# A change to a kernel

A Trainium2 kernel in raw Bass. Each change is traced through the code before it is run; then its result is given, and at the end why.

## The inputs

From the reference program:

~~~python
kernel_name = 'mk_early_fusion_d1_tok_img1024_r4_e52a6f'
~~~

The reference program's inputs, by name, type and shape:

~~~text
x: float32 [32, 3, 64, 64]
txt: float32 [32, 128, 256]
L0_tok_W: float32 [256, 768]
L0_tok_b: float32 [256]
L0_tok_pos_emb: float32 [16, 256]
L0_attn_time_decay: float32 [256]
L0_attn_time_first: float32 [256]
L0_attn_time_mix: float32 [256]
L0_attn_Wk: float32 [256, 256]
L0_attn_Wv: float32 [256, 256]
L0_attn_Wr: float32 [256, 256]
L0_attn_Wo: float32 [256, 256]
L0_ffn_w_gate: float32 [768, 256]
L0_ffn_w_up: float32 [768, 256]
L0_ffn_w_down: float32 [256, 768]
~~~

## The kernel

This version passes the check below. Parts that the changes do not touch are left out, as marked.

~~~python
from contextlib import ExitStack
import concourse.bass as bass
from concourse import mybir
ALU = mybir.AluOpType
ACT = mybir.ActivationFunctionType
F32 = mybir.dt.float32
I16 = mybir.dt.int16
U16 = mybir.dt.uint16
I32 = mybir.dt.int32
F16 = mybir.dt.float16
AX = mybir.AxisListType
ABSMAX = bass.bass_isa.ReduceOp.max
P = 128
C = 256
CH = C // P
B = 32
NTXT = 128
NIMG = 16
T = NTXT + NIMG
TP = T + 1
PS = 16
CIN = 3
IMG = 64
PX = IMG // PS
KT = CIN * PS * PS // P
HID = 768
M = HID // P
BLK = 32
SEQS = 2
W = CH * SEQS * TP
HW = SEQS * TP
CT = SEQS * NTXT
NCH = B // SEQS
ICH = B * NIMG // CT
NALL = NCH + ICH
TOK = NALL * CT
FT = 2 * CT
NF = TOK // FT
NU = 2 * NF + 4
LN_EPS = 1e-5
K_EPS = 1e-16
WARM = (8, 8, 7, 7, 20)
EXP_CLAMP = 1.1420073898156842e26
QMAX = 32767.0
WMAX = 7.0
TINY = 1e-12
SIGQ = 65536.0
EXPONENT = 0x7F800000
HEAD = 2.0 ** -11
def fused_block(nc, x, txt, tok_w, tok_b, pos, tdecay, tfirst, tmix, wk, wv, wr, wo, wg, wu, wd, out):
    ctx = ExitStack()
    with ctx:
        def sb(name, shape, dt=F32):
            return ctx.enter_context(nc.sbuf_tensor(name, shape, dt))
        def sem(name):
            return ctx.enter_context(nc.semaphore(name))
        h2_dram = nc.dram_tensor("h2_scratch", [NALL, P, 2 * C], F32).ap()
        XQ = sb("XQ", [P, NALL * 2 * C])
        WT = sb("WT", [P, 3 * CH * HID])
        BIG = sb("BIG", [P, M * TOK])
        WORK = sb("WORK", [P, 10240])
        used = {"BIG": 0, "WORK": 0}
        def cut(where, size):
            region = BIG if where == "BIG" else WORK
            at = used[where]
            used[where] = at + size
            return region[:, at:at + size]
# ... lines 68 to 72 left out
        gate = BIG[:, :].rearrange("p (m t) -> p m t", m=M)
        projT = [cut("BIG", CH * C).rearrange("p (h o) -> p h o", h=CH) for _ in range(4)]
        x_rows = WORK[:, 0:KT * P * PX].rearrange("p (c i x k) -> p c x i k", c=CIN, i=PS, x=PX)
        x_patch = cut("BIG", KT * P * PX)
        xT = cut("BIG", KT * P * PX).rearrange("p (f t) -> p f t", f=KT)
        wtokT = cut("BIG", KT * C).rearrange("p (f o) -> p f o", f=KT)
        pos_bias = cut("BIG", PX * C).rearrange("p (x o) -> p x o", x=PX)
        raw_tok = cut("BIG", CH * KT * P)
        raw_attn_all = cut("BIG", 4 * CH * C)
        raw_attn = [raw_attn_all[:, k * CH * C:(k + 1) * CH * C] for k in range(4)]
        raw_ffn = [cut("BIG", CH * HID), WT[:, 2 * HID:4 * HID], WT[:, 4 * HID:6 * HID]]
        ximgT = cut("BIG", CH * B * NIMG).rearrange("p (h s n) -> p h s n", h=CH, n=NIMG)
        rimgT = cut("BIG", CH * B * NIMG).rearrange("p (h s n) -> p h s n", h=CH, n=NIMG)
        z = [raw_tok[:, k * W:(k + 1) * W] for k in range(2)]
        xm = [raw_attn_all[:, k * CH * SEQS * T:(k + 1) * CH * SEQS * T] for k in range(2)]
        u = [cut("BIG", W) for _ in range(2)]
        xn = [cut("WORK", 2 * C) for _ in range(2)]
        h2 = [cut("WORK", 2 * C) for _ in range(2)]
        x2 = [cut("WORK", 2 * C) for _ in range(2)]
        xp = [cut("WORK", W) for _ in range(2)]
        am = [cut("WORK", W) for _ in range(2)]
        ke = [cut("WORK", W) for _ in range(2)]
        kv = [cut("WORK", W) for _ in range(2)]
        Pn2 = cut("WORK", 2 * W)
        Pn = [Pn2[:, k * W:(k + 1) * W] for k in range(2)]
        wint = Pn2[:, 0:HID].bitcast(I16)
        Pd = [cut("WORK", W) for _ in range(2)]
        assert used["BIG"] <= M * TOK and used["WORK"] <= 10240, used
        def h2_of(i, p):
            return xn[1] if isinstance(i, int) and i == NALL - 1 else h2[p]
        def x2_of(i, p):
            return xn[0] if isinstance(i, int) and i == NALL - 1 else x2[p]
        xint = [xn[p].bitcast(I16) for p in range(2)]
        U = 3 * FT // 2
        gq = [WORK[:, k * U:(k + 1) * U].bitcast(I16).rearrange("p (m t) -> p m t", m=3) for k in range(2)]
        sq = [WORK[:, (2 + k) * U:(3 + k) * U].bitcast(U16).rearrange("p (m t) -> p m t", m=3) for k in range(2)]
        sg = [WORK[:, (4 + 2 * k) * U:(6 + 2 * k) * U].rearrange("p (m t) -> p m t", m=3) for k in range(2)]
        up_kept = WORK[:, 8 * U:8 * U + M * FT].rearrange("p (m t) -> p m t", m=M)
        g2q, uq = gq, [s.bitcast(I16) for s in sq]
        OU = M * CT // 2
        oq = [WORK[:, k * OU:(k + 1) * OU].bitcast(I16).rearrange("p (m t) -> p m t", m=M) for k in range(2)]
        res = [WORK[:, 2 * OU + k * 2 * C:2 * OU + (k + 1) * 2 * C] for k in range(2)]
        op = [[XQ[:, (2 * k + n) * OU:(2 * k + n + 1) * OU].bitcast(F16).rearrange("p (m t) -> p m t", m=M)
               for n in range(2)] for k in range(2)]
        h2r = [XQ[:, 4 * OU + k * 2 * C:4 * OU + (k + 1) * 2 * C] for k in range(2)]
        ident = sb("ident", [P, P])
        sel = sb("sel", [PX + 1, P])
        chan = sb("chan", [P, 3, CH])
        decay = sb("decay", [P, CH])
        dec1 = sb("dec1", [P, CH])
        first = sb("first", [P, CH])
        omt = sb("omt", [P, CH])
        epsc = sb("epsc", [P, 1])
        mhalf = sb("mhalf", [P, 4])
        lneps = sb("lneps", [P, 4])
        scratch = sb("scratch", [P, 1])
        warm = sb("warm", [P, 1])
        st = [sb(f"st{k}", [P, 4, 6]) for k in range(3)]
        mv = [sb(f"mv{k}", [P, 4, 2]) for k in range(3)]
        rs = [sb(f"rs{k}", [P, 4]) for k in range(3)]
        nm = [sb(f"nm{k}", [P, 4]) for k in range(3)]
        mn = [sb(f"mn{k}", [P, 4]) for k in range(3)]
        ve = [sb(f"ve{k}", [P, 4]) for k in range(3)]
        xmax = sb("xmax", [P, NALL])
        gmax = sb("gmax", [P, 5, NU])
        amax = sb("amax", [P, 8])
        top = sb("top", [P, 4])
        top_q = sb("top_q", [P, 1], I16)
        top_s = sb("top_s", [P, 1], U16)
        tot = sb("tot", [P, 8])
# ... lines 143 to 150 left out
        PSUM = ctx.enter_context(nc.psum_tensor("PSUM", [P, 8, 512], F32))
        KB, VB, RB, TEXT_T, TEXT_O = PSUM[:, 0:2, 0:SEQS * T], PSUM[:, 2:4, 0:SEQS * T], PSUM[:, 4:6, 0:SEQS * T], 6, 7
        def t_bank(i):
            return 2 + i - NCH if isinstance(i, int) and i >= NCH else TEXT_T
        def o_bank(i):
            return i - NCH if isinstance(i, int) and i >= NCH else TEXT_O
        S = {}
# ... lines 158 to 168 left out
        block = ctx.enter_context(nc.Block())
        def loop(eng, count, body):
            body(0)
            with eng.Fori(1, count) as j:
                body(j)
        def units(j, before=0):
            n = 2 * j + before
            return [(n, 0, 0, 3), (n + 1, 1, 3, 6)]
        def first_units():
            return [(0, 0, 0, 1), (1, 1, 1, 2), (2, 0, 2, 3), (3, 1, 3, 6)]
        def last_units(j, before=0):
            n = 2 * j + before
            return [(n, 0, 0, 3), (n + 1, 1, 3, 4), (n + 2, 0, 4, 5), (n + 3, 1, 5, 6)]
        SCALARS = ("x_step", "x_recip", "gate_unit", "gate_step", "gate_recip", "gate_factor",
                   "up_unit", "g2_unit", "up_step", "g2_step", "up_factor", "g2_factor",
                   "o_unit", "o_step", "o_factor", "out_step")
        def col(name, n=1):
            k = SCALARS.index(name)
            return sc[:, k:k + n]
        def later(j):
            return not (isinstance(j, int) and j == 0)
# ... lines 190 to 213 left out
        JOBS = prep_jobs()
        NJ = len(JOBS)
        NTOKW = KT // 2
        NTOKJ = NTOKW + KT
        NATTJ = NTOKJ + 4
        NLATE = NATTJ + M // 2
        def prep_bank(n):
            return n % 4 if n < NLATE else (6, 7, 0, 1, 2, 3)[n - NLATE]
        def bank_view(n):
            return PSUM[:, prep_bank(n), :].rearrange("p (a b) -> p a b", a=2)
        @block.sync
        def _(sp):
# ... lines 226 to 228 left out
            for c in range(CIN):
                sp.dma_start(WORK[:, c * PS * IMG:(c + 1) * PS * IMG], xv[c]).then_inc(S[f"ximg_in{c}"], 16)
            sp.dma_start(pos_bias[0:PX], pos.rearrange("(y x) o -> y x o", x=PX)).then_inc(S["pos_in"], 16)
            sp.dma_start(pos_bias[PX:PX + 1], tok_b[None, None, :].to_broadcast([1, PX, C])).then_inc(S["pos_in"], 16)
            for n, wsrc in enumerate((wk, wv, wr, wo)):
                sp.dma_start(raw_attn[n].rearrange("p (h f) -> p h f", h=CH),
                             wsrc.rearrange("(h p) f -> p h f", p=P)).then_inc(S["attn_in"], 16)
            tv = txt.rearrange("(n s) t c -> n t s c", s=SEQS)
            def load_txt(j):
                for p in range(2):
                    if later(j):
                        sp.wait_ge(S[f"txt_in{p}"], 16 * j)
                    sp.dma_start(XQ[:, bass.ds((2 * j + p) * 2 * C, 2 * C)].rearrange("p (s c) -> p s c", s=SEQS),
                                 tv[bass.ds(2 * j + p, 1)].rearrange("n t s c -> (n t) s c")).then_inc(S[f"txt_in{p}"], 16)
            load_txt(0)
            for n, (wsrc, parts) in enumerate(((wg, M), (wu, M), (wd, CH))):
# ... lines 245 to 278 left out
        def _(pool):
# ... lines 280 to 295 left out
            def norm_rows(k, a, b, names, i):
                s_ve, s_rs, s_nm = (S[n] for n in names)
                nc.gpsimd.tensor_tensor(ve[k][:, a:b], mv[k][:, a:b, 1], lneps[:, a:b], ALU.add).then_inc(s_ve, 1)
                pool.wait_ge(s_ve, 2 * i + 1)
                nc.gpsimd.tensor_tensor(rs[k][:, a:b], ve[k][:, a:b], mhalf[:, a:b], ALU.pow).then_inc(s_rs, 1)
                nc.gpsimd.tensor_scalar(mn[k][:, a:b], mv[k][:, a:b, 0], -1.0, None, ALU.mult).then_inc(s_ve, 1)
                pool.wait_ge(s_ve, 2 * i + 2)
                pool.wait_ge(s_rs, i + 1)
                nc.gpsimd.tensor_tensor(nm[k][:, a:b], mn[k][:, a:b], rs[k][:, a:b], ALU.mult).then_inc(s_nm, 1)
            def norm(e, p, s1=True, s4=True):
                if s1:
                    pool.wait_ge(S["mv1"], e + 1)
                    if not (isinstance(e, int) and e < 2):
                        pool.wait_ge(S["xn1"], SEQS * (e - 1))
                if s4:
                    pool.wait_ge(S["mv2"], e - 3)
                    if not (isinstance(e, int) and e < 6):
                        pool.wait_ge(S["x2_ready"], SEQS * (e - 5))
                norm_rows(p, 0 if s1 else SEQS, 2 * SEQS if s4 else SEQS, ("ve", "rs", "nm"), e)
            def img_columns(i, p):
                if not (isinstance(i, int) and i < 2):
                    pool.wait_ge(S["xm_ready"], i - 1)
                nc.gpsimd.tensor_copy(
                    xp[p].rearrange("p (h s t) -> p h s t", h=CH, t=TP)[:, :, :, 1:1 + NIMG],
                    ximgT[:, :, bass.ds(SEQS * i, SEQS), :]).then_inc(S["xp_img"], 1)
            def mix(i, p):
                pool.wait_ge(S["am_ready"], CH * (i + 1))
                pool.wait_ge(S["ax_ready"], CH * (i + 1))
                m = xm[p].rearrange("p (g t) -> p g t", t=T)
                nc.gpsimd.tensor_tensor(m, m, am[p].rearrange("p (g t) -> p g t", t=TP)[:, :, 0:T], ALU.add).then_inc(S["xm_ready"], 1)
            def denominator(i, p):
                pool.wait_ge(S["z_ready"], CH * (i + 1))
                pool.wait_ge(S["pd"], i + 1)
                nc.gpsimd.tensor_tensor(z[p][:, 0:W - 1], z[p][:, 0:W - 1], Pd[p][:, 0:W - 1], ALU.add).then_inc(S["den"], 1)
            def numerator(i, p, between=None):
                pool.wait_ge(S["fk"], CH * (i + 1))
                nc.gpsimd.tensor_tensor(Pn[p][:, 0:W - 1], Pn[p][:, 0:W - 1], kv[p][:, 1:W], ALU.add).then_inc(S["wkv"], 1)
                if between:
                    between()
                pool.wait_ge(S["wkv"], i + 1)
                pool.wait_ge(S["u_ready"], i + 1)
                nc.gpsimd.tensor_tensor(Pn[p][:, 0:W - 1], Pn[p][:, 0:W - 1], u[p][:, 1:W], ALU.mult).then_inc(S["num"], 1)
            def keep_img(i, p):
                pool.wait_ge(S["rw"], i + 1)
                nc.gpsimd.tensor_copy(rimgT[:, :, bass.ds(SEQS * i, SEQS), :],
                                      Pn[p].rearrange("p (h s t) -> p h s t", h=CH, t=TP)[:, :, :, 0:NIMG]
                                      ).then_inc(S["rimg"], 1)
            def step(i, p, s4=True, a2=True, a3=True):
                if s4:
                    keep_img(i - 1, 1 - p)
                denominator(i, p)
                numerator(i, p)
                norm(i + 3, 1 - p, s1=a3, s4=s4)
                if a2:
                    mix(i + 2, p)
                if a3:
                    img_columns(i + 3, 1 - p)
            def weight_total(n):
                pool.wait_ge(S["wloc"], n + 1)
                nc.gpsimd.partition_all_reduce(wtot[:, n:n + 1], wloc[:, n:n + 1], P, ABSMAX).then_inc(S["wtot"], 1)
# ... lines 356 to 384 left out
            def total(n, a, b):
                pool.wait_ge(S["loc"], n + 1)
                nc.gpsimd.partition_all_reduce(tot[:, a:b], amax[:, a:b], P, ABSMAX).then_inc(S["tot"], 1)
# ... lines 388 to 393 left out
        def _(pe):
            pe.wait_ge(S["ident"], 2)
            def prep(a, b):
                for n in range(a, b):
                    srcs, dst, src_sem, val = JOBS[n]
                    pe.wait_ge(S[src_sem], val)
                    before = n - 4
                    if before >= NATTJ:
                        pe.wait_ge(S["prep_lo"], before - NATTJ + 1)
                    elif before >= 0:
                        pe.wait_ge(S["prep_e"], before + 1)
                    for k, s in enumerate(srcs):
                        last = nc.tensor.transpose(PSUM[:, prep_bank(n), k * P:(k + 1) * P], s, ident[:])
                    last.then_inc(S["prep_t"], 1)
            def tok(f):
                pe.wait_ge(S["prep_e"], NTOKW + f + 1)
                for g in range(PX):
                    nc.tensor.matmul(PSUM[:, 4 + g, 0:C], xT[:, f, g * P:(g + 1) * P], wtokT[:, f, :],
                                     start=(f == 0), stop=False)
            def tok_pos():
                pe.wait_ge(S["pos_in"], 32)
                pe.wait_ge(S["sel"], 2)
                for g in range(PX):
                    nc.tensor.matmul(PSUM[:, 4 + g, 0:C], sel[:], pos_bias[0:PX + 1, g, :],
                                     start=False, stop=True).then_inc(S["tok_psum"], 1)
            def transpose_chunk(src, done, bank=TEXT_T):
                for h in range(CH):
                    for s in range(SEQS):
                        at = (h * SEQS + s) * P
                        last = nc.tensor.transpose(PSUM[:, bank, at:at + P], src[:, s * C + h * P:s * C + (h + 1) * P], ident[:])
                last.then_inc(done, 1)
            def t1(i, p):
                pe.wait_ge(S["xn1"], SEQS * (i + 1))
                if not (isinstance(i, int) and i < 5):
                    pe.wait_ge(S["xq_ready"], i - 4)
                elif i > 0:
                    pe.wait_ge(S["xp_txt"], i)
                transpose_chunk(xn[p], S["t1"])
# ... lines 432 to 444 left out
            def add_h(bank, i, s):
                return nc.tensor.matmul(PSUM[:, bank, s * C:(s + 1) * C], ident[:], XQ[:, bass.ds(i * 2 * C + s * C, C)],
                                        start=False, stop=True)
            def wo_txt(i, p):
                pe.wait_ge(S["rw"], i + 1)
                if not (isinstance(i, int) and i == 0):
                    pe.wait_ge(S["h2_ready"], i)
                r = Pn[p].rearrange("p (h s t) -> p h s t", h=CH, t=TP)
                for s in range(SEQS):
                    for ih in range(CH):
                        nc.tensor.matmul(PSUM[:, TEXT_O, s * C:(s + 1) * C], r[:, ih, s, NIMG:T], projT[3][:, ih, :],
                                         start=(ih == 0), stop=False)
                    last = add_h(TEXT_O, i, s)
                last.then_inc(S["o_psum"], 1)
            def wo_img(k):
                pe.wait_ge(S["rimg"], NCH)
                r = rimgT.rearrange("p h s (y x) -> p h x (s y)", x=PX)
                for s in range(SEQS):
                    for ih in range(CH):
                        last = nc.tensor.matmul(PSUM[:, o_bank(NCH + k), s * C:(s + 1) * C],
                                                r[:, ih, k * SEQS + s, :], projT[3][:, ih, :],
                                                start=(ih == 0), stop=False)
                    last = add_h(o_bank(NCH + k), NCH + k, s)
                last.then_inc(S["o_psum"], 1)
            def t2(i, p, xp_count):
                pe.wait_ge(S["x2_ready"], SEQS * (i + 1))
                pe.wait_ge(S["xp_txt"], xp_count)
                if not (isinstance(i, int) and (i == 0 or i >= NCH)):
                    pe.wait_ge(S["xq_ready"], i)
                transpose_chunk(x2_of(i, p), S["t2"], t_bank(i))
            def step(i, p, s4=True, s5=True, nxt=True, text=True):
# ... lines 476 to 485 left out
                if nxt:
                    kvr(i + 1, 1 - p, (2,))
            def warm_up(count):
                for _ in range(count):
                    nc.tensor.matmul(PSUM[:, TEXT_O, 0:P], ident[:], ident[:], start=True, stop=True)
# ... lines 491 to 533 left out
            PAIRS = [(0, 0), (0, 1), (1, 0)]
            def product(j, wT, done, freed):
                for m in range(M):
                    freed(j, m)
                    for ih in range(CH):
                        for k, (a, b) in enumerate(PAIRS):
                            last = nc.tensor.matmul(PSUM[:, m, :], wT[a][:, ih, m * P:(m + 1) * P],
                                                    xq[:, bass.ds(j, 1), 2 * b:2 * b + 2, ih, :].rearrange("p j r t -> p (j r) t"),
                                                    start=(ih == 0 and k == 0), stop=(ih == CH - 1 and k == len(PAIRS) - 1))
                    last.then_inc(done, 1)
            def gate_free(j, m):
                if later(j):
                    pe.wait_ge(S["g_sb"], M * j - M + m + 1)
            def gate_step(j):
                pe.wait_ge(S["xh"], j + 1)
                pe.wait_ge(S["xl"], j + 1)
                product(j, wgT, S["g_psum"], gate_free)
# ... lines 551 to 563 left out
            def up_max_free(j, m):
                if later(j):
                    if m % 3 == 0:
                        pe.wait_ge(S["u_max"], 2 * j - 1 + m // 3)
                elif m < 4:
                    pe.wait_ge(S["prep_lo"], NLATE + 3 + m - NATTJ)
                else:
                    pe.wait_ge(S["g_sb"], M * (NF - 1) + m + 1)
            loop(pe, NF, lambda j: product(j, wuT, S["u_psum"], up_max_free))
            def up_free(j, m):
                if not later(j):
                    pe.wait_ge(S["u_kept"], m + 1)
                elif isinstance(j, int) and j == 1:
                    pe.wait_ge(S["uq_ready"], min(m, 3) + 1)
                elif isinstance(j, int) and m % 3 == 0:
                    pe.wait_ge(S["uq_ready"], 5 + m // 3)
                elif m % 3 == 0:
                    pe.wait_ge(S["uq_ready"], 2 * j + 3 + m // 3)
# ... lines 582 to 585 left out
            def down_step(j, halves=False):
                for p in range(2):
                    if later(j):
                        pe.wait_ge(S["res_ready"], 2 * j - 1 + p)
                    for s in range(SEQS):
                        if s == 0 or halves and p == 0:
                            count = s + 1 if halves and p == 0 else 2 * j + p + 2
                            pe.wait_ge(S["oh_ready"], count)
                            pe.wait_ge(S["ol_ready"], count)
                        for m in range(M):
                            for k, (b, a) in enumerate(PAIRS):
# ... lines 597 to 607 left out
        def _(act):
# ... lines 609 to 616 left out
            nc.scalar.activation(first[:], chan[:, 1, :], ACT.Exp).then_inc(S["decay_first"], 1)
            nc.scalar.activation(omt[:], chan[:, 2, :], ACT.Copy, bias=1.0, scale=-1.0).then_inc(S["omt_ready"], 1)
            act.wait_ge(S["decay_e"], 1)
            nc.scalar.activation(decay[:], dec1[:], ACT.Exp, scale=-1.0).then_inc(S["decay_n"], 1)
            def prep(a, b):
                for n in range(a, b):
                    dst = JOBS[n][1]
                    act.wait_ge(S["prep_t"], n + 1)
                    if NTOKW <= n < NTOKJ:
                        nc.scalar.copy(dst, PSUM[:, prep_bank(n), :]).then_inc(S["prep_e"], 1)
                    elif n < NATTJ:
                        nc.scalar.copy(dst, bank_view(n)).then_inc(S["prep_e"], 1)
                    else:
                        nc.scalar.copy(dst[0], bank_view(n)).then_inc(S["prep_hi"], 1)
            def normalise(dst, src, k, first_col, e, s_out):
                act.wait_ge(S["nm"], e + 1)
                for s in range(SEQS):
                    c = first_col + s
                    nc.scalar.activation(dst[:, s * C:(s + 1) * C], src(s), ACT.Identity, bias=nm[k][:, c:c + 1],
                                         scale=rs[k][:, c:c + 1]).then_inc(s_out, 1)
            def a1(i, p):
                if not (isinstance(i, int) and i < 2):
                    act.wait_ge(S["t1"], i - 1)
                normalise(xn[p], lambda s: XQ[:, bass.ds(i * 2 * C + s * C, C)], p, 0, i, S["xn1"])
            def a2x(i, p):
                act.wait_ge(S["t1"], i + 1)
                if not (isinstance(i, int) and i < 2):
                    act.wait_ge(S["xm_ready"], i - 1)
                cols = xp[p].rearrange("p (h s t) -> p h s t", h=CH, t=TP)
                nc.scalar.copy(cols[:, :, :, 1 + NIMG:TP],
                               PSUM[:, TEXT_T, :].rearrange("p (h s t) -> p h s t", h=CH, t=NTXT)).then_inc(S["xp_txt"], 1)
            def a2m(i, p):
                cols = xp[p].rearrange("p (h s t) -> p h s t", h=CH, t=TP)
                act.wait_ge(S["xp_txt"], i + 1)
                act.wait_ge(S["xp_img"], i + 1)
                for h in range(CH):
                    nc.scalar.activation(am[p][:, h * HW:(h + 1) * HW], xp[p][:, h * HW:(h + 1) * HW], ACT.Copy,
                                         scale=omt[:, h:h + 1]).then_inc(S["am_ready"], 1)
                if not (isinstance(i, int) and i < 2):
                    act.wait_ge(S["r_psum"], i - 1)
                for h in range(CH):
                    nc.scalar.activation(xm[p][:, h * SEQS * T:(h + 1) * SEQS * T].rearrange("p (s t) -> p s t", t=T),
                                         cols[:, h, :, 1:TP], ACT.Copy, scale=chan[:, 2, h:h + 1]).then_inc(S["ax_ready"], 1)
            def a3f(i, p):
                act.wait_ge(S["pn"], i + 1)
                for h in range(CH):
                    nc.scalar.activation(kv[p][:, h * HW:(h + 1) * HW], kv[p][:, h * HW:(h + 1) * HW], ACT.Copy,
                                         scale=first[:, h:h + 1]).then_inc(S["fk"], 1)
            def a3k(i, p):
                act.wait_ge(S["k_psum"], i + 1)
                if not (isinstance(i, int) and i < 2):
                    act.wait_ge(S["pd"], i - 1)
                    act.wait_ge(S["z_ready"], CH * (i - 1))
                cols = ke[p].rearrange("p (h s t) -> p h s t", h=CH, t=TP)
                nc.scalar.activation(cols[:, :, :, 1:TP], KB.rearrange("p h (s t) -> p h s t", t=T), ACT.Exp).then_inc(S["exp_k"], 1)
            def a3r(i, p):
                act.wait_ge(S["r_psum"], i + 1)
                if not (isinstance(i, int) and i < 2):
                    act.wait_ge(S["num"], i - 1)
                cols = u[p].rearrange("p (h s t) -> p h s t", h=CH, t=TP)
                nc.scalar.activation(cols[:, :, :, 1:TP], RB.rearrange("p h (s t) -> p h s t", t=T), ACT.Tanh,
                                     scale=0.5).then_inc(S["tanh_r"], 1)
                act.wait_ge(S["tanh_r"], i + 1)
                nc.scalar.activation(u[p], u[p], ACT.Copy, scale=0.5, bias=0.5).then_inc(S["u_ready"], 1)
            def a3z(i, p):
                act.wait_ge(S["ke_min"], i + 1)
                if not (isinstance(i, int) and i < 2):
                    act.wait_ge(S["rw"], i - 1)
                for h in range(CH):
                    n = HW if h < CH - 1 else HW - 1
                    nc.scalar.activation(z[p][:, h * HW:h * HW + n], ke[p][:, h * HW + 1:h * HW + 1 + n], ACT.Identity,
                                         bias=epsc[:], scale=first[:, h:h + 1]).then_inc(S["z_ready"], 1)
            def a4h(i, p, j):
                act.wait_ge(S["o_psum"], i + 1)
                if isinstance(i, int) and i < 2:
                    act.wait_ge(S["img_t"], i + 1)
                elif not (isinstance(i, int) and i == NALL - 1):
                    act.wait_ge(S["st2"], SEQS * (i - 1))
                    act.wait_ge(S["x2_ready"], SEQS * (i - 1))
                    act.wait_ge(S[f"h2_out{p}"], 16 * j)
                nc.scalar.copy(h2_of(i, p), PSUM[:, o_bank(i), :]).then_inc(S["h2_ready"], 1)
            def a4(i, p):
                act.wait_ge(S["h2_ready"], i + 1)
                if not (isinstance(i, int) and (i < 2 or i == NALL - 1)):
                    act.wait_ge(S["t2"], i - 1)
                    act.wait_ge(S["x2_max"], i - 1)
                normalise(x2_of(i, p), lambda s: h2_of(i, p)[:, s * C:(s + 1) * C], p, SEQS, i + 4, S["x2_ready"])
            def a5(i, p):
                act.wait_ge(S["t2"], i + 1)
                nc.scalar.copy(XQ[:, bass.ds(i * 2 * C, 2 * C)], PSUM[:, t_bank(i), :]).then_inc(S["xq_ready"], 1)
            def step(i, p, j, s4=True, s5=True, nxt=True, text=True):
                a3z(i, p)
# ... lines 709 to 729 left out
            for g in range(PX):
                nc.scalar.activation(h2[g // 2][:, (g % 2) * C:(g % 2 + 1) * C], PSUM[:, 4 + g, 0:C], ACT.Identity,
                                     bias=nm[2][:, g:g + 1], scale=rs[2][:, g:g + 1]).then_inc(S["img_xn"], 1)
            prep(NATTJ, NLATE)
            for k in range(ICH):
# ... lines 735 to 760 left out
            a4(NCH - 1, 1)
            a4h(NCH + 1, 1, NCH // 2)
            for k in range(NCH, NALL):
                a5(k - 1, (k - 1) % 2)
                a4(k, k % 2)
            a5(NALL - 1, 1)
            act.wait_ge(S["x_scale"], 1)
            act.wait_ge(S["xq_ready"], NALL)
            def x_integers(j, p):
                if not (isinstance(j, int) and j < 2):
                    act.wait_ge(S["xl"], j - 1)
                nc.scalar.activation(xint[p], XQ[:, bass.ds(j * 4 * C, 4 * C)], ACT.Copy, scale=col("x_recip")).then_inc(S["xi"], 1)
            x_integers(0, 0)
            act.wait_ge(S["h2_out1"], 16 * (NALL // 2))
            x_integers(1, 1)
            def gate_copies(j, ahead=None):
                for m in range(M):
                    act.wait_ge(S["g_psum"], M * j + m + 1)
                    nc.scalar.copy(gate[:, m, bass.ds(j * FT, FT)], PSUM[:, m, :]).then_inc(S["g_sb"], 1)
                    if m == 1 and ahead is not None:
                        x_integers(j + 2, ahead)
            with act.Fori(0, (NF - 3) // 2) as k:
                for p in range(2):
                    gate_copies(2 * k + p, p)
            gate_copies(NF - 3, 0)
            gate_copies(NF - 2)
            gate_copies(NF - 1)
            for n in (NLATE, NLATE + 3):
                act.wait_ge(S["prep_t"], n + 3)
                prep(n, n + 3)
            def gate_integers(n, p, a, b, j, count, from_dve=None):
                if not (isinstance(n, int) and n < 2):
                    act.wait_ge(S["g2_ready"], n - 1)
                q, g, r = gq[p][:, 0:b - a], sg[p][:, 0:b - a], sq[p][:, 0:b - a]
                if from_dve is not None:
                    act.wait_ge(S["gq_dve"], from_dve)
                else:
                    nc.scalar.activation(q, gate[:, a:b, bass.ds(j * FT, FT)], ACT.Copy,
                                         scale=col("gate_factor")).then_inc(S["gq_ready"], 1)
                    act.wait_ge(S["gq_ready"], count)
                nc.scalar.activation(g, q, ACT.Sigmoid, scale=col("gate_step")).then_inc(S["sg_ready"], 1)
                act.wait_ge(S["sg_ready"], n + 1)
                nc.scalar.activation(r, g, ACT.Copy, scale=SIGQ).then_inc(S["sq_ready"], 1)
            nc.scalar.activation(warm[:], epsc[:], ACT.Sigmoid)
            act.wait_ge(S["scal"], 1)
            for p in range(2):
                act.wait_ge(S[f"h2_out{p}"], 16 * (NALL // 2))
            for unit in first_units():
                gate_integers(*unit, 0, unit[0] + 1)
            def odd_and_even(k):
                for j, own in ((2 * k + 1, (1, None)), (2 * k + 2, (2, 3))):
                    for unit, o in zip(units(j, 2), own):
                        gate_integers(*unit, j, 4 + 3 * k + (o or 0), None if o else k + 1)
            with act.Fori(0, (NF - 3) // 2) as k:
                odd_and_even(k)
            kl = (NF - 3) // 2
            first_half, second_half = units(NF - 2, 2)
            gate_integers(*first_half, NF - 2, 4 + 3 * kl + 1)
            gate_integers(*second_half, NF - 2, None, kl + 1)
            for n, p, a, b in units(NF - 1, 2):
                gate_integers(n, p, a, b, NF - 1, 4 + 3 * kl + 2 + p)
                for m in range(a, b):
                    act.wait_ge(S["u_psum"], M * (NF - 1) + m + 1)
                    nc.scalar.copy(up_kept[:, m, :], PSUM[:, m, :]).then_inc(S["u_kept"], 1)
                if p == 0:
                    act.wait_ge(S["g_top"], 1)
                    nc.scalar.activation(top_q[:], top[:, 0:1], ACT.Copy, scale=col("gate_factor")).then_inc(S["top"], 1)
                    act.wait_ge(S["top"], 1)
                    nc.scalar.activation(top[:, 1:2], top_q[:], ACT.Sigmoid, scale=col("gate_step")).then_inc(S["top"], 1)
                    act.wait_ge(S["top"], 2)
                    nc.scalar.activation(top_s[:], top[:, 1:2], ACT.Copy, scale=SIGQ).then_inc(S["top"], 1)
            def factors(n, p, a, b, j, up):
                if not (isinstance(n, int) and n < 2):
                    act.wait_ge(S["o_ready"], n - 1)
                nc.scalar.activation(g2q[p][:, 0:b - a], gate[:, a:b, bass.ds(j * FT, FT)], ACT.Copy,
                                     scale=col("g2_factor")).then_inc(S["g2q_ready"], 1)
                if up is PSUM:
                    act.wait_ge(S["d_psum"], M * j + b)
                nc.scalar.activation(uq[p][:, 0:b - a], up[:, a:b, :], ACT.Copy,
                                     scale=col("up_factor")).then_inc(S["uq_ready"], 1)
            act.wait_ge(S["scal"], 2)
            for unit in first_units():
                factors(*unit, 0, PSUM)
            for unit in units(0, 4):
                factors(*unit, 1, PSUM)
            for unit in units(1, 4):
                factors(*unit, NF - 1, up_kept)
            with act.Fori(2, NF - 2) as j:
                for unit in units(j, 4):
                    factors(*unit, j, PSUM)
            for unit in last_units(NF - 2, 4):
                factors(*unit, NF - 2, PSUM)
            def product_integers(j):
                for p in range(2):
                    n = 2 * j + p
                    if later(j):
                        act.wait_ge(S["ol_ready"], n)
                    if later(j) or p:
                        nc.scalar.activation(oq[p], gate[:, :, bass.ds(n * CT, CT)], ACT.Copy,
                                             scale=col("o_factor")).then_inc(S["oq_ready"], 1)
                        continue
                    for s in range(SEQS):
                        nc.scalar.activation(oq[p][:, :, s * P:(s + 1) * P], gate[:, :, s * P:(s + 1) * P], ACT.Copy,
                                             scale=col("o_factor")).then_inc(S["oq_ready"], 1)
            act.wait_ge(S["scal"], 3)
            loop(act, NALL // 2, product_integers)
        @block.vector
        def _(dve):
            links = [0]
            def link(ins):
                links[0] += 1
                ins.then_inc(S["chain"], 1)
                dve.wait_ge(S["chain"], links[0])
# ... lines 874 to 877 left out
            def weight_steps(n):
                dve.wait_ge(S[f"ffn_in{n}"], 16)
                wb = raw_ffn[n].rearrange("p (k b) -> p k b", b=BLK)
                link(nc.vector.tensor_reduce(bmax[:, n, :], wb, AX.X, ALU.max, apply_absolute_value=True))
                link(nc.vector.tensor_scalar(bmax[:, n, :], bmax[:, n, :], 1.0 / WMAX, TINY, ALU.mult, ALU.max))
                nc.vector.tensor_reduce(wloc[:, n:n + 1], bmax[:, n, :], AX.X, ALU.max).then_inc(S["wloc"], 1)
                link(nc.vector.reciprocal(brec[:, n, :], bmax[:, n, :]))
            def weight_units(n):
                a, b = n, n + 1
                dve.wait_ge(S["wtot"], n + 1)
                link(nc.vector.tensor_scalar(wpow[:, a:b].bitcast(I32), wtot[:, a:b].bitcast(I32), EXPONENT, None, ALU.bitwise_and))
                link(nc.vector.tensor_scalar(wunit[:, a:b], wpow[:, a:b], HEAD, None, ALU.mult))
                link(nc.vector.reciprocal(wfac[:, a:b], wunit[:, a:b]))
            def weight_values(n):
                wb = raw_ffn[n].rearrange("p (k b) -> p k b", b=BLK)
                wi = wint.rearrange("p (k b) -> p k b", b=BLK)
                link(nc.vector.tensor_tensor(wi, wb, brec[:, n, :].unsqueeze(2).to_broadcast([P, CH * HID // BLK, BLK]), ALU.mult))
                link(nc.vector.tensor_scalar(bmax[:, n, :], bmax[:, n, :], wfac[:, n:n + 1], None, ALU.mult))
                link(nc.vector.tensor_scalar(wi, wi, WMAX, -WMAX - 1.0, ALU.min, ALU.max))
                nc.vector.tensor_tensor(wb, wi, bmax[:, n, :].unsqueeze(2).to_broadcast([P, CH * HID // BLK, BLK]),
                                        ALU.mult).then_inc(S["wdeq"], 1)
            def weight_low(a, b):
                for n in range(a, b):
                    dve.wait_ge(S["prep_hi"], n - NATTJ + 1)
                    nc.vector.tensor_tensor(JOBS[n][1][1], bank_view(n), JOBS[n][1][0], ALU.subtract).then_inc(S["prep_lo"], 1)
            def stats(k, src, first_row, s_st, s_mv, i):
                for s in range(SEQS):
                    nc.vector.bn_stats(st[k][:, first_row + s, :], src(s)).then_inc(s_st, 1)
                dve.wait_ge(s_st, SEQS * (i + 1))
                nc.vector.memset(scratch[:], 0.0)
                for s in range(SEQS):
                    ins = nc.vector.bn_aggr(mv[k][:, first_row + s, :], st[k][:, first_row + s, :])
                ins.then_inc(s_mv, 1)
            def s1(i, p, j):
                dve.wait_ge(S[f"txt_in{p}"], 16 * (j + 1))
                if not (isinstance(i, int) and i < 2):
                    dve.wait_ge(S["nm"], i - 1)
                stats(p, lambda s: XQ[:, bass.ds(i * 2 * C + s * C, C)], 0, S["st1"], S["mv1"], i)
            def s3a(i, p):
                dve.wait_ge(S["exp_k"], i + 1)
                nc.vector.tensor_scalar(ke[p], ke[p], EXP_CLAMP, None, ALU.min).then_inc(S["ke_min"], 1)
                dve.wait_ge(S["ke_min"], i + 1)
                dve.wait_ge(S["v_psum"], i + 1)
# ... lines 921 to 933 left out
            def s3b(i, p):
                dve.wait_ge(S["den"], i + 1)
                nc.vector.reciprocal(z[p][:, 0:W - 1], z[p][:, 0:W - 1]).then_inc(S["rec"], 1)
                dve.wait_ge(S["rec"], i + 1)
                dve.wait_ge(S["num"], i + 1)
                nc.vector.tensor_tensor(Pn[p][:, 0:W - 1], Pn[p][:, 0:W - 1], z[p][:, 0:W - 1], ALU.mult).then_inc(S["rw"], 1)
            def s4a(i, p):
                dve.wait_ge(S["h2_ready"], i + 1)
                if not (isinstance(i, int) and i < 2):
                    dve.wait_ge(S["nm"], i + 3)
                stats(p, lambda s: h2_of(i, p)[:, s * C:(s + 1) * C], SEQS, S["st2"], S["mv2"], i)
            def s4b(i, p):
                dve.wait_ge(S["x2_ready"], SEQS * (i + 1))
                nc.vector.tensor_reduce(xmax[:, bass.ds(i, 1)], x2_of(i, p), AX.X, ALU.max, apply_absolute_value=True).then_inc(S["x2_max"], 1)
            def step(i, p, j, s4=True, a3=True):
                s3a(i, p)
                if a3:
                    s1(i + 3, 1 - p, j + 1 + p)
                if not (isinstance(i, int) and i < 3):
                    s4b(i - 3, 1 - p)
                if s4:
                    s4a(i - 1, 1 - p)
                s3b(i, p)
# ... lines 957 to 1004 left out
            dve.wait_ge(S["x2_max"], NALL)
            def largest(n, rows, meanwhile=None):
                for k, src in rows:
                    ins = nc.vector.tensor_reduce(amax[:, k:k + 1], src, AX.X, ALU.max)
                ins.then_inc(S["loc"], 1)
                if meanwhile:
                    meanwhile()
                dve.wait_ge(S["tot"], n + 1)
            def step_sizes(what, k, n=1):
                step, unit, factor = (col(what + w, n) for w in ("_step", "_unit", "_factor"))
                link(nc.vector.tensor_tensor(step, tot[:, k:k + n], unit, ALU.mult))
                link(nc.vector.tensor_scalar(step, step, 1.0 / QMAX, TINY, ALU.mult, ALU.max))
                link(nc.vector.reciprocal(factor, step))
                nc.vector.tensor_tensor(factor, factor, unit, ALU.mult).then_inc(S["scal"], 1)
            largest(0, ((0, xmax[:]),))
            link(nc.vector.tensor_scalar(col("x_step"), tot[:, 0:1], 1.0 / QMAX, TINY, ALU.mult, ALU.max))
            nc.vector.reciprocal(col("x_recip"), col("x_step")).then_inc(S["x_scale"], 1)
            parts_of_x = XQ[:, :].bitcast(F16).rearrange("p (j r t) -> p j r t", j=NF, r=2)
            def x_parts(j, p):
                dve.wait_ge(S["xi"], j + 1)
                hi = parts_of_x[:, bass.ds(j, 1), 0].rearrange("p j t -> p (j t)")
                lo = parts_of_x[:, bass.ds(j, 1), 1].rearrange("p j t -> p (j t)")
                nc.vector.tensor_copy(hi, xint[p]).then_inc(S["xh"], 1)
                dve.wait_ge(S["xh"], j + 1)
                nc.vector.tensor_tensor(lo, xint[p], hi, ALU.subtract).then_inc(S["xl"], 1)
# ... lines 1030 to 1033 left out
            link(nc.vector.tensor_tensor(col("gate_unit"), col("x_step"), wunit[:, 0:1], ALU.mult))
            link(nc.vector.tensor_tensor(col("up_unit"), col("x_step"), wunit[:, 1:2], ALU.mult))
            def gate_max(n, p, a, b, j):
                dve.wait_ge(S["g_sb"], M * j + b)
                nc.vector.tensor_reduce(gmax[:, 0, bass.ds(n, 1)], gate[:, a:b, bass.ds(j * FT, FT)],
                                        AX.XY, ALU.max, apply_absolute_value=True).then_inc(S["g_max"], 1)
            def gate_top(n, p, a, b, j):
                nc.vector.tensor_reduce(gmax[:, 4, bass.ds(n, 1)], gate[:, a:b, bass.ds(j * FT, FT)],
                                        AX.XY, ALU.max).then_inc(S["g_tops"], 1)
            with dve.Fori(0, (NF - 3) // 2) as k:
                for p in range(2):
                    j = 2 * k + p
                    x_parts(j + 2, p)
                    for unit in units(j):
                        gate_max(*unit, j)
                        gate_top(*unit, j)
            x_parts(NF - 1, 0)
            for unit in units(NF - 3):
                gate_max(*unit, NF - 3)
                gate_top(*unit, NF - 3)
            for unit in units(NF - 2):
                gate_max(*unit, NF - 2)
            for unit in last_units(NF - 1):
                gate_max(*unit, NF - 1)
            dve.wait_ge(S["g_max"], 2 * NF + 2)
            largest(1, ((1, gmax[:, 0, 0:2 * NF + 2]),), lambda: weight_low(NLATE, NLATE + 3))
            step_sizes("gate", 1)
            dve.wait_ge(S["scal"], 1)
            link(nc.vector.tensor_scalar(col("g2_unit"), col("gate_step"), 1.0 / SIGQ, None, ALU.mult))
            weight_low(NLATE + 3, NJ)
            def up_max(j, p, up):
                nc.vector.tensor_reduce(gmax[:, 1, bass.ds(2 * j + p, 1)], up[:, 3 * p:3 * p + 3, :], AX.XY, ALU.max,
                                        apply_absolute_value=True).then_inc(S["u_max"], 1)
            def gate_times_sigmoid(n, p, a, b, j):
                dve.wait_ge(S["sq_ready"], n + 1)
                nc.vector.tensor_tensor_reduce(gate[:, a:b, j * FT:(j + 1) * FT], gq[p][:, 0:b - a], sq[p][:, 0:b - a],
                                               -1.0, 0.0, ALU.mult, ALU.max, gmax[:, 2, n:n + 1]).then_inc(S["g2_ready"], 1)
            def integers_ahead(n, p, a, b, j):
                dve.wait_ge(S["g2_ready"], n - 1)
                nc.vector.tensor_scalar(gq[p][:, 0:b - a], gate[:, a:b, j * FT:(j + 1) * FT], col("gate_factor"),
                                        None, ALU.mult).then_inc(S["gq_dve"], 1)
            for unit in units(NF - 2):
                gate_top(*unit, NF - 2)
            for n, p, a, b in first_units():
                gate_times_sigmoid(n, p, a, b, 0)
                if n < 2:
                    gate_top(*units(NF - 1)[n], NF - 1)
                if b % 3 == 0:
                    dve.wait_ge(S["u_psum"], b)
                    up_max(0, p if b == 6 else 0, PSUM)
            integers_ahead(*units(1, 2)[1], 1)
            for j in range(1, NF - 1):
                for n, p, a, b in units(j, 2):
                    gate_times_sigmoid(n, p, a, b, j)
                    dve.wait_ge(S["u_psum"], M * j + b)
                    up_max(j, p, PSUM)
                if j % 2 == 0:
                    integers_ahead(*units(j + 1, 2)[1], j + 1)
            first_half, second_half = units(NF - 1, 2)
            dve.wait_ge(S["g_tops"], 2 * NF)
            nc.vector.tensor_reduce(top[:, 0:1], gmax[:, 4, 0:2 * NF], AX.X, ALU.max).then_inc(S["g_top"], 1)
            gate_times_sigmoid(*first_half, NF - 1)
            dve.wait_ge(S["u_kept"], 3)
            up_max(NF - 1, 0, up_kept)
            dve.wait_ge(S["top"], 3)
            link(nc.vector.tensor_tensor(top[:, 2:3], top_q[:], top_s[:], ALU.mult))
            gate_times_sigmoid(*second_half, NF - 1)
            dve.wait_ge(S["u_kept"], 6)
            up_max(NF - 1, 1, up_kept)
            dve.wait_ge(S["u_max"], 2 * NF)
            dve.wait_ge(S["g2_ready"], 2 * NF + 2)
            link(nc.vector.tensor_reduce(top[:, 3:4], gmax[:, 2, 0:2 * NF + 2], AX.X, ALU.max))
            largest(2, ((2, gmax[:, 1, 0:2 * NF]), (3, top[:, 2:4])))
# ... lines 1107 to 1109 left out
            def gate_times_up(n, p, a, b, j):
                dve.wait_ge(S["g2q_ready"], n + 1)
                dve.wait_ge(S["uq_ready"], n + 1)
                nc.vector.tensor_tensor(gate[:, a:b, bass.ds(j * FT, FT)], g2q[p][:, 0:b - a], uq[p][:, 0:b - a],
                                        ALU.mult).then_inc(S["o_ready"], 1)
            def o_max(n, p, a, b, j):
                dve.wait_ge(S["o_ready"], n + 1)
                nc.vector.tensor_reduce(gmax[:, 3, bass.ds(n, 1)], gate[:, a:b, bass.ds(j * FT, FT)], AX.XY, ALU.max,
                                        apply_absolute_value=True).then_inc(S["o_max"], 1)
            def behind(sequence, before):
                for now in sequence:
                    gate_times_up(*now)
                    if before:
                        o_max(*before)
                    before = now
                return before
# ... lines 1126 to 1136 left out
            def to_float(j, p):
                n = 2 * j + p
                if later(j):
                    dve.wait_ge(S["y_psum"], n - 1)
                for count, t in ([(n + 2, slice(0, CT))] if later(j) or p else [(1, slice(0, P)), (2, slice(P, CT))]):
                    dve.wait_ge(S["oq_ready"], count)
                    nc.vector.tensor_copy(op[p][0][:, :, t], oq[p][:, :, t]).then_inc(S["oh_ready"], 1)
                    dve.wait_ge(S["oh_ready"], count)
                    nc.vector.tensor_tensor(op[p][1][:, :, t], oq[p][:, :, t], op[p][0][:, :, t],
                                            ALU.subtract).then_inc(S["ol_ready"], 1)
            def result(j, p):
                dve.wait_ge(S["y_psum"], 2 * j + p + 1)
                dve.wait_ge(S[f"h2_in{p}"], 16 * (j + 1))
                if later(j):
                    dve.wait_ge(S[f"out{p}"], 16 * j)
                nc.vector.scalar_tensor_tensor(res[p], PSUM[:, p, :], col("out_step"), h2r[p], ALU.mult, ALU.add).then_inc(S["res_ready"], 1)
            def down(j):
                to_float(j, 1)
                result(j, 0)
                to_float(j + 1, 0)
                result(j, 1)
# ... lines 1158 to 1164 left out
_INS = ["x", "txt", "L0_tok_W", "L0_tok_b", "L0_tok_pos_emb", "L0_attn_time_decay", "L0_attn_time_first",
        "L0_attn_time_mix", "L0_attn_Wk", "L0_attn_Wv", "L0_attn_Wr", "L0_attn_Wo", "L0_ffn_w_gate",
        "L0_ffn_w_up", "L0_ffn_w_down"]
def kernel(**inputs):
# ... lines 1169 to 1173 left out
    for name in _INS:
        a = np.ascontiguousarray(inputs[name])
        arrays[f"in_{name}"] = a
        args.append(nc.dram_tensor(f"in_{name}", a.shape, mybir.dt.from_np(a.dtype), kind="ExternalInput").ap())
    args.append(nc.dram_tensor("out_0", (B, T, C), F32, kind="ExternalOutput").ap())
# ... lines 1179 to 1182 left out
~~~

## The check

Each version is built for the chip and then run in the instruction-level simulator with its race detector on. The run must end, and the outputs must be finite and agree with the reference within bounds. A version can fail by a data race, a semaphore race, a deadlock, NaN or inf, wrong values, a read of memory that it has not written, or a refusal by the build. The simulator fills memory that was never written with NaN and refuses most reads of bytes that still belong to an earlier tile. The race detector takes semaphore waits and drains, with what follows from them, as order. Queue order serves between TensorE's matmuls and transposes, except in the row-tile case below; on another engine it does not order a compute instruction's write after an earlier compute instruction's read, whatever the distance. It also counts as data races, when nothing orders them, two engines on one PSUM bank and 32-partition quadrant, reads included; two matmuls from different row tiles of one tiling mode into one bank and quadrant; and two Pool instructions in which different Q7 cores both read or both write the same 16 partitions, the cores being counted from each operand's start partition. A wait on an engine's compute instruction covers its earlier compute instructions. Most reads of SBUF or PSUM bytes last written under another tensor's name are refused, padding included.

## Change 1, to the kernel above

~~~diff
--- before.py
+++ after.py
@@ -104,7 +104,7 @@
             return xn[0] if isinstance(i, int) and i == NALL - 1 else x2[p]
         xint = [xn[p].bitcast(I16) for p in range(2)]
         U = 3 * FT // 2
-        gq = [WORK[:, k * U:(k + 1) * U].bitcast(I16).rearrange("p (m t) -> p m t", m=3) for k in range(2)]
+        gq = [WORK[:, k * U:(k + 1) * U].bitcast(I16).rearrange("p (m t) -> p m t", m=3) for k in (0, 1, 12, 8)]
         sq = [WORK[:, (2 + k) * U:(3 + k) * U].bitcast(U16).rearrange("p (m t) -> p m t", m=3) for k in range(2)]
         sg = [WORK[:, (4 + 2 * k) * U:(6 + 2 * k) * U].rearrange("p (m t) -> p m t", m=3) for k in range(2)]
         up_kept = WORK[:, 8 * U:8 * U + M * FT].rearrange("p (m t) -> p m t", m=M)
@@ -788,37 +788,47 @@
             for n in (NLATE, NLATE + 3):
                 act.wait_ge(S["prep_t"], n + 3)
                 prep(n, n + 3)
-            def gate_integers(n, p, a, b, j, count, from_dve=None):
+            def gate_integers(n, p, a, b, j, q):
+                if not (isinstance(n, int) and n < 4):
+                    act.wait_ge(S["g2_ready"], n - 3)
+                nc.scalar.activation(gq[q][:, 0:b - a], gate[:, a:b, bass.ds(j * FT, FT)], ACT.Copy,
+                                     scale=col("gate_factor")).then_inc(S["gq_ready"], 1)
+            def sigmoid(n, p, a, b, j, q, made, count, ahead=None):
+                g, r = sg[p][:, 0:b - a], sq[p][:, 0:b - a]
+                act.wait_ge(S[made], count)
+                if not (isinstance(n, int) and n < 2):
+                    act.wait_ge(S["sq_ready"], n - 1)
+                nc.scalar.activation(g, gq[q][:, 0:b - a], ACT.Sigmoid, scale=col("gate_step")).then_inc(S["sg_ready"], 1)
+                if ahead:
+                    gate_integers(*ahead)
                 if not (isinstance(n, int) and n < 2):
                     act.wait_ge(S["g2_ready"], n - 1)
-                q, g, r = gq[p][:, 0:b - a], sg[p][:, 0:b - a], sq[p][:, 0:b - a]
-                if from_dve is not None:
-                    act.wait_ge(S["gq_dve"], from_dve)
-                else:
-                    nc.scalar.activation(q, gate[:, a:b, bass.ds(j * FT, FT)], ACT.Copy,
-                                         scale=col("gate_factor")).then_inc(S["gq_ready"], 1)
-                    act.wait_ge(S["gq_ready"], count)
-                nc.scalar.activation(g, q, ACT.Sigmoid, scale=col("gate_step")).then_inc(S["sg_ready"], 1)
                 act.wait_ge(S["sg_ready"], n + 1)
                 nc.scalar.activation(r, g, ACT.Copy, scale=SIGQ).then_inc(S["sq_ready"], 1)
             nc.scalar.activation(warm[:], epsc[:], ACT.Sigmoid)
             act.wait_ge(S["scal"], 1)
             for p in range(2):
                 act.wait_ge(S[f"h2_out{p}"], 16 * (NALL // 2))
-            for unit in first_units():
-                gate_integers(*unit, 0, unit[0] + 1)
-            def odd_and_even(k):
-                for j, own in ((2 * k + 1, (1, None)), (2 * k + 2, (2, 3))):
-                    for unit, o in zip(units(j, 2), own):
-                        gate_integers(*unit, j, 4 + 3 * k + (o or 0), None if o else k + 1)
+            def at(k):
+                return [(*unit, j, q % 4) for q, (unit, j) in enumerate(
+                    [(unit, 2 * k + 1 + s) for s in range(3) for unit in units(2 * k + 1 + s, 2)][:5])]
+            now = [(*unit, 0, q) for q, unit in enumerate(first_units())] + [at(0)[0]]
+            gate_integers(*now[0])
+            for q in range(4):
+                sigmoid(*now[q], "gq_ready", q + 1, now[q + 1])
             with act.Fori(0, (NF - 3) // 2) as k:
-                odd_and_even(k)
+                now = at(k)
+                sigmoid(*now[0], "gq_ready", 3 * k + 5)
+                sigmoid(*now[1], "gq_dve", k + 1, now[2])
+                sigmoid(*now[2], "gq_ready", 3 * k + 6, now[3])
+                sigmoid(*now[3], "gq_ready", 3 * k + 7, now[4])
             kl = (NF - 3) // 2
-            first_half, second_half = units(NF - 2, 2)
-            gate_integers(*first_half, NF - 2, 4 + 3 * kl + 1)
-            gate_integers(*second_half, NF - 2, None, kl + 1)
-            for n, p, a, b in units(NF - 1, 2):
-                gate_integers(n, p, a, b, NF - 1, 4 + 3 * kl + 2 + p)
+            now = at(kl)
+            third, fourth = now[2], (*now[3][:-1], 0)
+            sigmoid(*now[0], "gq_ready", 3 * kl + 5)
+            sigmoid(*now[1], "gq_dve", kl + 1, third)
+            for (n, p, a, b, j, q), count, ahead in ((third, 3 * kl + 6, fourth), (fourth, 3 * kl + 7, None)):
+                sigmoid(n, p, a, b, j, q, "gq_ready", count, ahead)
                 for m in range(a, b):
                     act.wait_ge(S["u_psum"], M * (NF - 1) + m + 1)
                     nc.scalar.copy(up_kept[:, m, :], PSUM[:, m, :]).then_inc(S["u_kept"], 1)
@@ -1064,13 +1074,15 @@
             def up_max(j, p, up):
                 nc.vector.tensor_reduce(gmax[:, 1, bass.ds(2 * j + p, 1)], up[:, 3 * p:3 * p + 3, :], AX.XY, ALU.max,
                                         apply_absolute_value=True).then_inc(S["u_max"], 1)
+            def gate_buffer(n):
+                return gq[n % 4 if n < 2 * NF + 1 else 0]
             def gate_times_sigmoid(n, p, a, b, j):
                 dve.wait_ge(S["sq_ready"], n + 1)
-                nc.vector.tensor_tensor_reduce(gate[:, a:b, j * FT:(j + 1) * FT], gq[p][:, 0:b - a], sq[p][:, 0:b - a],
+                nc.vector.tensor_tensor_reduce(gate[:, a:b, j * FT:(j + 1) * FT], gate_buffer(n)[:, 0:b - a], sq[p][:, 0:b - a],
                                                -1.0, 0.0, ALU.mult, ALU.max, gmax[:, 2, n:n + 1]).then_inc(S["g2_ready"], 1)
             def integers_ahead(n, p, a, b, j):
-                dve.wait_ge(S["g2_ready"], n - 1)
-                nc.vector.tensor_scalar(gq[p][:, 0:b - a], gate[:, a:b, j * FT:(j + 1) * FT], col("gate_factor"),
+                dve.wait_ge(S["g2_ready"], n - 3)
+                nc.vector.tensor_scalar(gate_buffer(n)[:, 0:b - a], gate[:, a:b, j * FT:(j + 1) * FT], col("gate_factor"),
                                         None, ALU.mult).then_inc(S["gq_dve"], 1)
             for unit in units(NF - 2):
                 gate_top(*unit, NF - 2)
~~~

### Trace

1. The diff in order.
 - `gq` grows from two views of WORK to four, at offsets k·U for k = 0, 1, 12, 8.
 - On ACT, `gate_integers` becomes a lone scaled copy into `gq[q]`. A new `sigmoid` does the Sigmoid into `sg[p]`, optionally issues the next unit's integers, then writes `sq[p]`. Semaphores touched: `gq_ready`, `g2_ready`, `sg_ready`, `sq_ready`, `gq_dve`.
 - The driver code uses `at(k)`, a Fori body of four sigmoids, and a tail for n = 16..19.
 - On DVE, `gate_buffer(n)` picks n % 4, or 0 for n = 19. `integers_ahead` waits `n - 3`.

2. Sizes. B=32, CT=256, NCH=16, ICH=2, NALL=18, TOK=4608, FT=512, NF=9, M=6, U=768.
 - WORK columns: `gq[0]` 0..768, `gq[1]` 768..1536, `gq[2]` 9216..9984, `gq[3]` 6144..6912.
 - `sq` takes 1536..3072, `sg` takes 3072..6144, and `up_kept` takes 6144..9216.
 - 9984 is below 10240, so the new views lie inside WORK. Each is 768 fp32 columns, which is 1536 int16 = 3×512, so the rearrange is legal. `gq[2]` starts exactly where `up_kept` ends. `gq[3]` overlaps `up_kept` m = 0 and part of m = 1.

3. Do the new places collide with earlier tenants? `gq[2]` lies on `Pd`, and `gq[3]` lies on `ke[1]` and `kv[0]`. These belong to the text phase. ACT waits `scal` ≥ 1 before the first integers. DVE raises it after `x2_max` ≥ NALL and after all gate maxima, so the attention work feeding x2 lies before it. No read precedes a write under the new use, since each unit's integers are written first. The tensor name is still WORK.

4. Does the unit list match on both engines? `at(k)` yields n = 4k+4 .. 4k+8 with q = 0,1,2,3,0, which is n % 4.
 - k=0: n=4,5 (j=1), 6,7 (j=2), 8 (j=3).
 - k=2, the last trip: n=12..15 and n=16 ahead (j=7).
 - Tail k=3: n=16,17 (j=7), 18,19 (j=8), with n=19 moved to buffer 0.
 - DVE `gate_buffer`: `n % 4 if n < 2 * NF + 1 else 0`, so 18→2 and 19→0. The indices agree.

5. `gq_ready` counts. Before the loop come n=0 and the aheads n=1,2,3,4, which makes 5. Each trip adds three (n=4k+6, 4k+7, 4k+8). Waits are 3k+5, 3k+6 and 3k+7: 5,6,7 for k=0 and 11,12,13 for k=2. The tail waits 14, then 15 (n=18) and 16 (n=19). Each wait is met by the right increment, and only ACT raises the semaphore.

6. `gq_dve`: DVE prepares n=5, then 9, 13, 17 after j=2, 4, 6. ACT waits 1, 2, 3 and 4 for those same units. `integers_ahead(9)` waits `g2_ready` ≥ 6, so n=5, the previous user of `gq[1]`, has been read. The ACT read of n=5 precedes `sq_ready` 6, on which DVE waited before that unit. This place is ordered.

7. `sg` and `sq` reuse. Sigmoid n writes `sg[p]` after `sq_ready` ≥ n-1, so the copy that read n-2 has completed. The copy to `sq[p]` waits `g2_ready` ≥ n-1, so DVE has read n-2. Both hold at n=4 (3 and 3) and n=19 (18 and 18).

8. Can `up_kept` overwrite live `gq[3]`? Its users are n=3, 7, 11, 15. The first `up_kept` copy follows sigmoid n=18, which waited `g2_ready` ≥ 17 and `sg_ready` ≥ 19. The DVE read of n=15 raised `g2_ready` to 16, and ACT's own read of it is covered as well. The move of n=19 to buffer 0 avoids the overlap there.

9. Is each ACT integer write ordered after the last reader of its buffer? The guard is
 `act.wait_ge(S["g2_ready"], n - 3)`.
 `g2_ready` reaches m+1 when DVE finishes unit m. For a ring of four the previous user is n-4, and its finish gives n-3.
 - n=4: waits 1, covers unit 0.
 - n=8: waits 5, covers unit 4.
 - n=18: buffer 2, previous user 14, waits 15. Covered.
 - n=19: buffer 0. The previous user is 16, not 15. The wait is 16, which covers units 0..15 only. Unit 16's read gives 17.

10. Does another line order the write for n=19 after DVE's read of unit 16? The ACT sequence is as follows.
 - `sigmoid` 16: waits `gq_ready` 14, `sq_ready` 15, `g2_ready` 15, `sg_ready` 17; raises `sq_ready` to 17.
 - `sigmoid` 17: waits `gq_dve` 4, `sq_ready` 16; Sigmoid; integers 18 after `g2_ready` 15; then `g2_ready` 16; raises `sq_ready` to 18.
 - `sigmoid` 18: waits `gq_ready` 15, `sq_ready` 17; Sigmoid from `gq[2]`; then `if ahead: gate_integers(*ahead)` writes `gq[0]` behind `g2_ready` ≥ 16.
 - Only after that comes `act.wait_ge(S["g2_ready"], n - 1)`, which is 17.
 `gq_dve` 4 comes from `integers_ahead(17)`, issued after unit 15 and before unit 16 on DVE. The `u_psum` waits of ACT stand after this sigmoid. The remaining waits are on ACT's own increments. None covers DVE's unit 16.

11. The opposite side: `gate_times_sigmoid(16)` reads `gate_buffer(16)`, which is `gq[0]`, after `sq_ready` ≥ 17. That orders it after ACT's unit 16 only. Both accesses touch WORK 0..768 on all 128 partitions, one as a read on DVE and one as a write on ACT. The engines are independent processors that meet only through semaphores, as the Trainium skill says in its big-picture page. The pair is therefore unordered. If the write won, unit 16's product would mix in integers from j=8.

12. Other places, briefly. The integers for n=19 read `gate[:, 3:6]` at j=8, which DVE rewrites only after `sq_ready` 20. Deadlock: PE's j=8 needs `u_max` 15 and 16, which follow DVE units 16 and 17, and ACT has already released both without waiting on PE. Each ahead waits on units whose `sq_ready` is already issued, so no cycle shows. `factors` starts behind `scal` 2, after all `g2_ready`, so `g2q = gq` indexed by p stays safe. The operands are SBUF int16, uint16 and fp32 on ACT and DVE, as before.

13. Weighing. Indices, counts, space and the `up_kept` overlap close. One fault stands: the last unit is moved to buffer 0, which shortens the reuse distance from four to three, while its wait stays at `n - 3`. The missing order is a fact of the waits on every schedule, so the race detector should report ACT's write of `gq[0]` for n=19 against DVE's read for n=16. Wrong values would only follow from an unlucky schedule. The forecast is a data race.

Verdict before the run: it fails with a data race (chance of passing: 4 in 100).

### Result

The version failed with a data race.

~~~text
RaceCondition: Single-core race (core 0)
WRITE(WORK) without proper synchronization with prior op READ(WORK) which is DVE instruction #463, but this WRITE is only synchronized with DVE instructions through #462.
Prior Instruction I-3813 : DVE TENSOR_TENSOR_REDUCE_MULT_MAX wait:S[sq_ready]>=17 out=[dt.float32@BIG_set+3584:[[27648, 128], [4608, 3], [1, 512]], dt.float32@gmax_set+60:[[110, 128], [1, 1]]] in=[dt.int16@WORK_set:[[20480, 128], [1, 1536]], dt.uint16@WORK_set+3072:[[20480, 128], [1, 1536]], 0, -1] isa_opcode=174 verify=True op_name=TENSOR_TENSOR_REDUCE_MULT_MAX rd1_en=True subdim=0 shape=CustomDveShape.TTSS imm2=0.0 row=1 perf_max=0 stateful=False 
Current Instruction I-2842 : ACT Activation wait:S[g2_ready]>=16 out=[dt.int16@WORK_set:[[20480, 128], [1, 1536]]] in=[dt.float32@BIG_set+17920:[[27648, 128], [4608, 3], [1, 512]], 0, dt.float32@sc_set+5:[[16, 128], [1, 1]], 0] func=ActivationFunctionType.Copy  update:S[gq_ready]++1
~~~

## Trying a fix

Steps 9 and 10 found this. I-2842 is ACT's integer write for n=19 into `gq[0]`, behind `g2_ready` >= 16; I-3813 is DVE's unit 16 read, behind `sq_ready` >= 17. Only the moved unit needs one count more, 17.

~~~diff
--- before.py
+++ after.py
@@ -791,5 +791,5 @@
             def gate_integers(n, p, a, b, j, q):
                 if not (isinstance(n, int) and n < 4):
-                    act.wait_ge(S["g2_ready"], n - 3)
+                    act.wait_ge(S["g2_ready"], n - 2 if isinstance(n, int) and n == 2 * NF + 1 else n - 3)
                 nc.scalar.activation(gq[q][:, 0:b - a], gate[:, a:b, bass.ds(j * FT, FT)], ACT.Copy,
                                      scale=col("gate_factor")).then_inc(S["gq_ready"], 1)
~~~

The write for n=19 now waits for 17, the count that unit 16 raises. Its `sq_ready` 17 is issued two sigmoids earlier, and ACT waits for the same 17 directly afterwards, so no cycle is added. Loop values of `n` are not ints and keep `n - 3`. Buffers, other counts and space stay the same. The risk left is a later fault that this message hid, around `up_kept` or in left-out lines. Chance of passing: 92 in 100.

The patched version passed the check.

The run confirms that a wait for 17 orders the n=19 write after DVE's unit 16 read, and that no later fault had been hidden under this check; the patched version was not run on a chip. The patch cures the fault without more order than needed: other units keep `n - 3`. The n=19 integers can no longer overlap DVE's unit 16, which sharing `gq[0]` with it never allowed.

## Why change 1 failed

A buffer's last reader must finish before the overwrite. The message reports that ACT's write of `gq[0]` for n=19 is not ordered after DVE's read of it for unit 16. Before the change, the ring had two buffers and every unit used `gq[p]`, so a wait of `n - 1` always covered the previous user, n-2. On a chip, a slow DVE read could take j=8 integers into that product; such corruption is possible but timing-dependent and not run.

The trace in hindsight. Steps 9 and 10 decided it, and both hold: step 9 compared the buffer's true previous user with the wait, and step 10 ruled out every other ordering wait.

Recounted: `gq_ready` reaches 14 after the Fori, `Pd` covers `gq[2]`, and `ke[1]` with `kv[0]` covers `gq[3]`.

The patched version keeps the same layout, counts and lookahead, so its pass also settles, for the check, the doubts about `up_kept`, the older tenants and deadlock. Step 3's closing on the text phase leaned partly on left-out lines of DVE's schedule.

To carry over. When a change sends a unit to a slot outside a buffer ring's rotation, find the slot's actual last readers on every engine, and check that the unit's write is ordered after each of them, by its own wait or by another.
